# A change to a kernel

A Trainium2 kernel in raw Bass. Each change is traced through the code before it is run; then its result is given, and at the end why.

## The inputs

The reference program's inputs, by name, type and shape:

~~~text
L0_attn_x: float32 [1, 2048, 128]
L0_attn_Wq: float32 [128, 1024]
L0_attn_bq: float32 [1024]
L0_attn_Wk: float32 [128, 1024]
L0_attn_bk: float32 [1024]
L0_attn_Wv: float32 [128, 1024]
L0_attn_bv: float32 [1024]
L0_attn_Wo: float32 [1024, 128]
L0_attn_bo: float32 [128]
L0_ffn_ln1_w: float32 [128]
L0_ffn_ln2_w: float32 [128]
L0_ffn_Wq: float32 [128, 128]
L0_ffn_bq: float32 [128]
L0_ffn_Wk: float32 [128, 32]
L0_ffn_bk: float32 [32]
L0_ffn_Wv: float32 [128, 32]
L0_ffn_bv: float32 [32]
L0_ffn_qn_w: float32 [8]
L0_ffn_kn_w: float32 [8]
L0_ffn_Wg: float32 [8, 8]
L0_ffn_bg: float32 [8]
L0_ffn_Wo: float32 [128, 128]
L0_ffn_bo: float32 [128]
L0_ffn_Wr: float32 [128, 8]
L0_ffn_br: float32 [8]
L0_ffn_W1: float32 [8, 128, 512]
L0_ffn_b1: float32 [8, 512]
L0_ffn_W2: float32 [8, 256, 128]
L0_ffn_b2: float32 [8, 128]
L1_attn_norm_w: float32 [128]
L1_attn_in_proj_w: float32 [772, 128]
L1_attn_conv_w: float32 [256, 4]
L1_attn_conv_b: float32 [256]
L1_attn_A_log: float32 [4]
L1_attn_D: float32 [4]
L1_attn_dt_bias: float32 [4]
L1_attn_out_proj_w: float32 [128, 256]
L1_ffn_w1_w: float32 [512, 128]
L1_ffn_w1_s: float32 [512]
L1_ffn_w2_w: float32 [512, 128]
L1_ffn_w2_s: float32 [512]
L1_ffn_h1_w: float32 [512, 512]
L1_ffn_h1_s: float32 [512]
L1_ffn_h2_w: float32 [512, 512]
L1_ffn_h2_s: float32 [512]
L1_ffn_w3_w: float32 [128, 512]
L1_ffn_w3_s: float32 [128]
~~~

## The kernel

This version passes the check below. Parts that the changes do not touch are left out, as marked.

~~~python
from contextlib import ExitStack
import numpy as np
import concourse.bass as bass
import concourse.mybir as mybir
F32 = mybir.dt.float32
F32R = mybir.dt.float32r
I32, U32 = mybir.dt.int32, mybir.dt.uint32
BF16 = mybir.dt.bfloat16
ALU = mybir.AluOpType
ACT = mybir.ActivationFunctionType
X_AXIS = mybir.AxisListType.X
P = 128
T = 2048
D = 128
NT = T // P
TB = 512
NB = T // TB
TPB = TB // P
# ... lines 19 to 27 left out
DI, NH, PD = 256, 4, 64
KW = 4
MI = DI // P
FH = 512
FO = FH // P
# ... lines 33 to 42 left out
SBUFS, PBUFS = 3, 6
# ... lines 44 to 48 left out
    def mark(self, instruction):
        instruction.then_inc(self.sem, 1)
        self.n += 1
        return self.n
    def settle(self):
        self.eng.wait_ge(self.sem, self.n)
    def alone(self, instruction):
        self.mark(instruction)
        self.settle()
def over(ap, n):
    return ap.unsqueeze(len(ap.shape)).broadcast_to(list(ap.shape) + [n])
def product(pe, dst, w, x, start, stop):
    (wh, wl), (xh, xl) = w, x
    pe.matmul(dst, wh, xh, start=start, stop=False)
    pe.matmul(dst, wh, xl, start=False, stop=False)
    return pe.matmul(dst, wl, xh, start=False, stop=stop)
def along(ap, n):
    return ap.unsqueeze(1).broadcast_to([ap.shape[0], n] + list(ap.shape[1:]))
def build(nc, io, out):
    ctx = ExitStack()
    with ctx:
        def sb(name, cols, dt=F32, rows=P):
            return ctx.enter_context(nc.sbuf_tensor(name, [rows, cols], dt))
        def sem(name):
            return ctx.enter_context(nc.semaphore(name))
        res = sb("res", NT * D)[:, :].rearrange("p (i d) -> p i d", i=NT)
# ... lines 75 to 78 left out
        with ExitStack() as first_names:
            xn, xnT, row, r1, r2, r3 = (first_names.enter_context(nc.sbuf_tensor(name, [P, cols], F32))
# ... lines 81 to 93 left out
        w3s_bc = small[:, 384:512]
# ... lines 95 to 106 left out
        convw = row[:, 284:292].rearrange("p (m k) -> p m k", m=MI)
# ... lines 108 to 119 left out
        qkv = r2[:, 16384:17920].rearrange("p (b i c) -> p b i c", b=2, i=TPB)
        rot = r2[:, 17920:18560].rearrange("p (i h d) -> p i h d", i=TPB, d=QD)
        rot_a = r2[:, 18560:18880].rearrange("p (i d h) -> p i d h", i=TPB, d=4)
        rot_b = r2[:, 18880:19200].rearrange("p (i d h) -> p i d h", i=TPB, d=4)
        sq_first = r1[:, 0:640].rearrange("p (i d h) -> p i d h", i=TPB, d=QD)
        sq = r2[:, 18560:19200].rearrange("p (i d h) -> p i d h", i=TPB, d=QD)
# ... lines 126 to 144 left out
        kvb = r2[:, 20224:20480].rearrange("p (j c) -> p j c", j=HC)
# ... lines 146 to 169 left out
        homes = ((r1, 12352, 5), (r1, 13120, 7), (r2, 8192, TPB))
        h2_rows = [a[:, at + HOME * i:at + HOME * i + DT] for a, at, n in homes for i in range(n)]
        h2 = [a[:, 0:D] for a in h2_rows]
        token_columns = [a[:, at:at + HOME * n].rearrange("p (i c) -> p i c", i=n)[:, :, D]
                         for a, at, n in homes]
        w1f, w2f = r2[:, 16384:20480], xnT
# ... lines 176 to 205 left out
        ysb = r3[:, 0:SLOTS * D].rearrange("p (t d) -> p t d", t=SLOTS)
# ... lines 207 to 217 left out
        hs_ = r2[:, 10240:10240 + SLOTS * DT].rearrange("p (t d) -> p t d", t=SLOTS)
        xsh, xsl = r1r[:, 8192:8192 + SLOTS * D], r1r[:, 11136:11136 + SLOTS * D]
        athf = r2[:, 13312:13824].rearrange("p (b f) -> p b f", b=2)
        xsf = r1[:, 8192:8192 + AHEAD * D]
        inp = r2[:, 0:772]
        owT = r2[:, 772:1028].rearrange("p (m d) -> p m d", m=MI)
        f1 = r2[:, 1028:1540]
        f2 = r2[:, 1540:2052]
        fh1 = r2[:, 2052:4100].rearrange("p (k o) -> p k o", k=FO)
        fh2 = r2[:, 4100:6148].rearrange("p (k o) -> p k o", k=FO)
        f3 = r2[:, 6148:6660].rearrange("p (k d) -> p k d", k=FO)
        f12f, f12hf, f12lf = r2[:, 1028:2052], r2r[:, 18500:19524], r2r[:, 1028:2052]
# ... lines 230 to 234 left out
        fal = r2r[:, 6660:8708].rearrange("p (k t) -> p k t", k=FO)
        fbh = r2r[:, 14336:16384].rearrange("p (k t) -> p k t", k=FO)
        fbl = r2r[:, 8708:10756].rearrange("p (k t) -> p k t", k=FO)
        xnTh, xnTl = xnr[:, :], r2r[:, 12292:14340]
        FSPLIT = [(f12f, f12hf, f12lf)] + [(fh2[:, k, :], fh2h[k], fh2l[:, k, :]) for k in range(FO)] + [(fh1, fh1h, fh1l)]
# ... lines 240 to 246 stand in the diff
        cdiag = r2[:, 14336:15360].rearrange("p (m k j) -> p m k j", m=MI, k=KW)
        ctap = r3[:, 7024:8048].rearrange("p (m k j) -> p m k j", m=MI, k=KW)
        ctaph, ctapl = (r2r[:, 14336 + a:15360 + a].rearrange("p (m k j) -> p m k j", m=MI, k=KW) for a in (0, 1024))
        inh = r3r[:, 9216:9732]
        wzh, wCh, wBh, wBdh = inh[:, 0:256], inh[:, 256:384], inh[:, 384:512], inh[:, 384:516]
# ... lines 252 to 255 left out
        btd = r2[:, 16388:18500].rearrange("p (i c) -> p i c", i=NT)
        z2 = r1[:, 0:4096].rearrange("p (m t) -> p m t", m=MI)
        xc = r1[:, 8200:12296].rearrange("p (m t) -> p m t", m=MI)
# ... lines 259 to 266 left out
        thc = r3[:, c0 + 256:c0 + 1280].rearrange("p (m t) -> p m t", m=MI)
        fc = [r3[:, k0 + 512:k0 + 1024], r3[:, k0 + 1024:k0 + 1536], xnT[:, 1024:1536], xnT[:, 1536:2048]]
# ... lines 269 to 277 left out
        ed = r3[:, c0 + 256:c0 + 1280].rearrange("p (b h t) -> p b h t", b=2, h=NH)
        ec = r3[:, c0 + 1280:c0 + 2304].rearrange("p (b h t) -> p b h t", b=2, h=NH)
        mm = r3[:, c0 + 2304:c0 + 3328].rearrange("p (b h t) -> p b h t", b=2, h=NH)
        cs = r3[:, c0 + 3328:c0 + 4352].rearrange("p (b h t) -> p b h t", b=2, h=NH)
        dtx = r3[:, c0 + 4352:c0 + 4864].rearrange("p (b h d) -> p b h d", b=2, h=NH)
        dtw = r3[:, c0 + 4864:c0 + 5376].rearrange("p (b h d) -> p b h d", b=2, h=NH)
        hst = r3[:, c0 + 5376:c0 + 5632].rearrange("p (h d) -> p h d", h=NH)
        yg = r3[:, c0 + 5632:c0 + 6144].rearrange("p (b m t) -> p b m t", b=2, m=MI)
        ps = ctx.enter_context(nc.psum_tensor("ps", [P, 8, 512], F32))
        vw_rows = nc.dram_tensor("summary_value_rows", (HEADS * NC, D), F32, kind="Internal").ap()
        hbuf = nc.dram_tensor("rows_by_expert", (ROWS, DT), F32, kind="Internal").ap()
        bias_dram = nc.dram_tensor("bias_parts", (3, 5 * E, P), BF16, kind="Internal").ap()
        tbuf = nc.dram_tensor("rows_by_token", (1 + T + SLOTS * P, D), F32, kind="Internal").ap()
# ... lines 291 to 400 left out
        s_ce = sem("chunk_exponentials")
        s_cm = sem("chunk_operands_from_pool")
        s_cx = sem("chunk_operands_from_dve")
        s_cy = sem("chunk_outputs")
        s_cg = sem("chunk_gated")
        s_ch = sem("chunk_state_ready")
        s_co = sem("chunk_projected")
        s_ca = sem("chunk_added")
# ... lines 409 to 417 left out
        s_f4 = sem("ffn_down_products")
        s_fr = sem("ffn_scaled")
# ... lines 420 to 426 left out
        s_fin = sem("result_ready")
        s_zth = sem("z_tanh")
        s_xc = sem("convolution_silu")
        s_cst = sem("chunk_state_products")
        s_out = sem("result_stored")
# ... lines 432 to 507 left out
        PROJ = ([("XS", 0)] + early(0) + [("XS", 1)] + late(0)[:2] + early(1) + [("XS", 2)] + late(0)[2:3] + early(2)
                + [("XS", 3)] + late(0)[3:] + early(3) + [("T", 0)] + late(1) + [("T", 1)] + late(2) + late(3)
                + [("T", 2), ("T", 3), ("A", 0)])
# ... lines 511 to 526 left out
        NCH = NT
        FFN_PE = [("UP", 0, o) for o in range(FO)]
        for b in range(NB):
# ... lines 530 to 532 left out
            FFN_PE += [("DOWN", b, 0)]
# ... lines 534 to 541 left out
        def ffn_bank(what, b, o, part=0):
            return FFN_BANKS[what, b, o][part][0]
# ... lines 544 to 547 left out
        res_flat = res.rearrange("p i d -> p (i d)")
# ... lines 549 to 552 left out
        def _(sp):
            def block_loaded(q):
                sp.dma_start(res[:, 4 * q:4 * q + 4, :],
# ... lines 556 to 571 left out
            for dst, name in ((bq0, "a_bq"), (bk0, "a_bk"), (bv0, "a_bv")):
                sp.dma_start(dst, io[name]).then_inc(s_w0, 16)
            sp.dma_start(cmask, io["cmask"]).then_inc(s_w0, 16)
            sp.dma_start(bo0_bc, io["a_bo"].broadcast_to([P, D])).then_inc(s_w0, 16)
# ... lines 576 to 578 left out
            for dst, name in ((wo, "f_Wo"), (wr, "f_Wr"), (ln2, "f_ln2"), (bgc, "f_bgc")):
                sp.dma_start(dst, io[name]).then_inc(s_wrest, 16)
            for dst, name, n in ((bo_bc, "f_bo", D), (br_bc, "f_br", E), (rank, "rank", E)):
                sp.dma_start(dst, io[name].broadcast_to([P, n])).then_inc(s_wrest, 16)
            sp.dma_start(row[:, 284:292], io["s_convw"]).then_inc(s_convw, 16)
            def spread_keys(b, groups=range(NKV)):
                sp.wait_ge(s_kc, b + 1)
                for g in groups:
                    for j in range(REP):
                        sp.dma_start(kst[32 * j:32 * j + 32, g, b * TB:b * TB + TB].bitcast(F32),
# ... lines 589 to 607 left out
            def blanked(pieces):
                for c in pieces:
                    sp.wait_ge(s_exp, 2 * BLANK_AT[c])
                    sp.dma_start(hbuf[TB * c:TB * c + TB, :].rearrange("(p r) d -> p (r d)", p=P), zeros
# ... lines 612 to 640 left out
            for dst, name in ((inp, "s_inT"), (f1, "g_w1T"), (f2, "g_w2T"),
                              (normw, "s_norm"), (convb, "s_convb"), (d2, "s_D"),
                              (w1s, "g_w1s"), (w2s, "g_w2s"), (h1s, "g_h1s"), (h2s, "g_h2s")):
                sp.dma_start(dst, io[name]).then_inc(s_l1w, 16)
            sp.dma_start(owT, io["s_outT"].rearrange("(m p) d -> p m d", p=P)).then_inc(s_l1w, 16)
            for dst, name in ((fh1, "g_h1T"), (fh2, "g_h2T"), (f3, "g_w3T")):
                sp.dma_start(dst, io[name].rearrange("(k p) o -> p k o", p=P)).then_inc(s_l1w, 16)
            for dst, name, n in ((dtb, "s_dtb", NH), (alog, "s_Alog", NH), (w3s_bc, "g_w3s", D)):
                sp.dma_start(dst, io[name].broadcast_to([P, n])).then_inc(s_l1w, 16)
# ... lines 650 to 652 left out
            for t in range(AHEAD, SLOTS):
                r = ahead[t - AHEAD] if t < AHEAD + 2 * GROUP else first_row(t)
                sp.dma_start(hs_[:, t, :], hbuf[bass.ds(r, P), :]).then_inc(s_hs[(t - AHEAD) // GROUP], 16)
            sp.wait_ge(s_ysc, 16 * SLOTS)
            for q in range(NB):
                sp.dma_start(tg[:, TPB * q:TPB * q + TPB, :],
# ... lines 659 to 667 stand in the diff
            pool.memset(wg, 0.0).then_inc(s_pad, 1)
            pool.wait_ge(s_pad, 1)
            step.alone(pool.memset(vp[:, :, :, :], 0.0))
            for g in range(NKV):
                at = (QD + 1) * (g % 2) + QD
                step.mark(pool.memset(vp[:, :, g, at:at + 1], 1.0))
                step.settle()
            pool.sem_inc(s_vp, 1)
            pool.wait_ge(s_const, 16)
            at = slice(0, 32)
            step.alone(pool.tensor_copy(selk[at].rearrange("p (j y) -> p j y", j=REP), along(ident[at, at], REP)))
            pool.sem_inc(s_sel, 1)
# ... lines 680 to 686 left out
            for k in DIAG:
# ... lines 688 to 694 left out
                for n in (2 * k, 2 * k + 1):
                    pool.wait_ge(s_exp, n + 1)
                    blk = probs[:, n % PBUFS, :, off:off + P]
                    pool.affine_select(blk, blk, [[0, 2], [1, P]], ALU.is_ge, nothing, base=0,
# ... lines 699 to 708 left out
            for i in range(NT - TPB, NT):
                rows_scattered(i)
                pool.sem_inc(s_pace, 1)
# ... lines 712 to 716 left out
            pool.memset(hst, 0.0).then_inc(s_ch, 1)
            for b in range(NB):
                pool.wait_ge(s_xn2, TPB * (b + 1))
                blk = slice(TPB * b, TPB * b + TPB)
                pool.tensor_tensor(res[:, blk, :], res[:, blk, :], xn[:, blk, :], ALU.add).then_inc(s_xnd, 1)
# ... lines 722 to 725 left out
            for i in range(NCH):
                b = i % 2
                if i >= 2:
                    pool.wait_ge(s_cy, i - 1)
                pool.wait_ge(s_ce, 2 * i + 1)
# ... lines 731 to 736 stand in the diff
        def _(act):
            step = Steps(act, s_a)
            def block_roots(b):
                at = slice(TPB * b, TPB * b + TPB)
                act.wait_ge(s_var, 2 * b + 1)
# ... lines 742 to 744 left out
            def features_copied(b):
                act.wait_ge(s_xnT, b + 1)
                act.activation(xnT[:, b * TB:b * TB + TB], ps[:, b, :], ACT.Copy).then_inc(s_xnTc, 1)
# ... lines 748 to 767 left out
            act.activation(kst[:, 0, 0:TB], ps[:, 1, :], ACT.Copy).then_inc(s_skc, 1)
# ... lines 769 to 790 left out
            def first_rows_copied(t):
                act.wait_ge(s_dn, t + 1)
                at = P * (t % 2)
                act.activation(ysb[:, t, :], ps[:, 6, at:at + D], ACT.Copy).then_inc(s_yev, 1)
            for k in range(LAST_STEP + 1):
                for n in (2 * k, 2 * k + 1):
# ... lines 797 to 803 left out
                    act.activation(probs[:, n % PBUFS, :, off:TB], ps[:, b:b + 2, off:TB], ACT.Exp
                                   ).then_inc(s_exp, 1)
                if k in SUMM_EXP:
                    u = SUMM_EXP[k]
                    act.wait_ge(s_sub, u + 1)
                    blk = sc[:, u % 2, :, 0:summ_chunks(summ_tile(u)[0])]
                    act.activation(blk, blk, ACT.Exp).then_inc(s_ex, 1)
# ... lines 811 to 844 left out
            for step_ in range(AHEAD, SLOTS + 2):
# ... lines 846 to 850 left out
                if step_ >= AHEAD + 2:
                    t = step_ - 2
                    act.wait_ge(s_dn, t + 1)
                    act.activation(ysb[:, t, :], ps[:, 6 + t % 2, 0:D], ACT.Copy).then_inc(s_yev, 1)
# ... lines 855 to 873 left out
            def xs_high(b):
                act.wait_ge(s_pj, proj_done("XS", b))
                act.activation(xsTh[:, PAD + b * TB:PAD + b * TB + TB], ps[:, proj_bank("XS", b), :], ACT.Copy
                               ).then_inc(s_xsTh, 1)
            def tokens_read(b):
                for k in range(2):
                    act.wait_ge(s_pj, proj_done(f"D{k}", b))
                    act.activation(btd[:, TPB * b + 2 * k:TPB * b + 2 * k + 2, :],
                                   ps[:, proj_bank(f"D{k}", b), 0:264].rearrange("p (i c) -> p i c", c=132), ACT.Copy
                                   ).then_inc(s_pja, 1)
            def states_read(b):
                for what, dst in (("C", CT), ("B", BT)):
# ... lines 886 to 905 left out
            def xn_high(b):
                act.wait_ge(s_pj, proj_done("T", b))
# ... lines 908 to 955 left out
            def last_gelu(b, o):
                act.wait_ge(s_f3, FO * b + o + 1)
                if b:
                    act.wait_ge(s_f4, b)
                act.activation(fc[o], ps[:, ffn_bank("MID2", b, o), :], ACT.Gelu, scale=h2s[:, o:o + 1]
                               ).then_inc(s_fg3, 1)
            def decays(i):
                b = i % 2
                act.wait_ge(s_cd, NH * (i + 1))
                act.activation(ed[:, b], ed[:, b], ACT.Exp).then_inc(s_ce, 1)
                act.wait_ge(s_c1, i + 1)
                if i >= 2:
                    act.wait_ge(s_cm, 2 * (i - 1))
                    act.wait_ge(s_ch, i)
                act.activation(ec[:, b], ps[:, 1, :].rearrange("p (h t) -> p h t", h=NH), ACT.Exp).then_inc(s_ce, 1)
# ... lines 971 to 992 left out
        def _(pe):
# ... lines 994 to 1038 left out
            def first_up(t):
                e = expert_of[t] = pe.value_load(expert_i[0:1, t:t + 1], min_val=0, max_val=E - 1)
                dst = ps[:, 2 + t % 2, :]
# ... lines 1042 to 1056 left out
            def first_down(t):
                e = expert_of[t]
                dst = ps[:, 6, P * (t % 2):P * (t % 2) + D]
# ... lines 1060 to 1266 left out
            for step_ in range(AHEAD, SLOTS + 2):
                if step_ < SLOTS:
# ... lines 1269 to 1271 left out
                    dst = ps[:, 2 + t % 2, :]
# ... lines 1273 to 1275 left out
                    pe.matmul(dst, pick[0:STACK, t:t + 1].broadcast_to([STACK, P]), biases[:, 0:2 * HID],
                              start=True, stop=False)
                    pe.matmul(dst, xsh[:, x], w1h[:, cols_], start=False, stop=False)
                    pe.matmul(dst, xsh[:, x], w1l[:, cols_], start=False, stop=False)
                    pe.matmul(dst, xsl[:, x], w1h[:, cols_], start=False, stop=True).then_inc(s_up, 1)
# ... lines 1281 to 1283 left out
                if step_ >= AHEAD + 2:
                    t = step_ - 2
                    e = expert_of[t]
                    dst = ps[:, 6 + t % 2, 0:D]
                    pe.wait_ge(s_amh, t + 1)
                    pe.wait_ge(s_yev, t - 1)
                    pe.matmul(dst, pick[0:STACK, t:t + 1].broadcast_to([STACK, P]), biases[:, 2 * HID:],
                              start=True, stop=False)
                    for c in range(FC):
                        m = pe.matmul(dst, athf[:, t % 2, P * c:P * c + P], w2f[:, bass.ds(e * (FC * D) + c * D, D)],
                                      start=False, stop=(c == FC - 1))
                    m.then_inc(s_dn, 1)
                if AHEAD + 1 <= step_ <= SLOTS:
# ... lines 1297 to 1300 left out
                    else:
                        pe.wait_ge(s_amh, AHEAD)
                        pe.wait_ge(s_tap, MI)
# ... lines 1304 to 1313 left out
            pe.wait_ge(s_tap, MI + 2)
            pe.wait_ge(s_flo, FO + 3)
            def bank_free(unit):
                for bank, before in FFN_BANKS[unit]:
                    if before is None:
                        continue
# ... lines 1320 to 1326 left out
                    else:
                        pe.wait_ge(s_fr, b + 1)
            def up(b, o):
                bank_free(("UP", b, o))
                x = (xnTh[:, b * TB:b * TB + TB], xnTl[:, b * TB:b * TB + TB])
                for i in range(2):
                    cols_ = slice(FH * i + P * o, FH * i + P * o + P)
                    m = product(pe, ps[:, ffn_bank("UP", b, o, i), :], (f12hf[:, cols_], f12lf[:, cols_]), x,
                                start=True, stop=True)
                m.then_inc(s_fu, 1)
            for what, b in PROJ:
                if (what, b) == ("T", 2):
                    pe.wait_ge(s_fs, 1)
                    pe.wait_ge(s_z2, 2 * NB)
                    pe.wait_ge(s_pjv, dve_read("T", 0))
# ... lines 1342 to 1354 left out
                x = (xsTh[:, PAD + b * TB:PAD + b * TB + TB], xsTl[:, PAD + b * TB:PAD + b * TB + TB])
# ... lines 1356 to 1375 left out
                elif what in ("c0", "c1"):
                    m_ = int(what[1])
                    for k in range(KW):
                        at = slice(b * TB + k, b * TB + k + TB)
                        m = product(pe, ps[:, bank, :], (ctaph[:, m_, k, :], ctapl[:, m_, k, :]),
                                    (xsTh[:, at], xsTl[:, at]), start=(k == 0), stop=(k == KW - 1))
                    m.then_inc(s_pj, 1)
                elif what == "T":
# ... lines 1384 to 1387 left out
                else:
                    pe.wait_ge(s_av, 1)
                    pe.matmul(ps[:, bank, 0:NT * NH], tri, av.rearrange("p i h -> p (i h)"), start=True, stop=True)
                    pe.matmul(ps[:, bank, P:2 * P], av2.rearrange("p r i h -> p (r i h)"), tri, start=True, stop=True
                              ).then_inc(s_pj, 1)
            def middle(b, o):
# ... lines 1394 to 1397 left out
                for k in range(FO):
                    pe.wait_ge(s_fal, FO * b + k + 1)
                    m = product(pe, ps[:, ffn_bank("MID1", b, o), :], (fh1h[:, k, out_cols], fh1l[:, k, out_cols]),
                                (fah[:, k, :], fal[:, k, :]), start=(k == 0), stop=(k == FO - 1))
                m.then_inc(s_f2, 1)
            def last(b, o):
                bank_free(("MID2", b, o))
                out_cols = slice(P * o, P * o + P)
                for k in range(FO):
                    pe.wait_ge(s_fbl, FO * b + k + 1)
                    m = product(pe, ps[:, ffn_bank("MID2", b, o), :], (fh2h[k][:, out_cols], fh2l[:, k, out_cols]),
                                (fbh[:, k, :], fbl[:, k, :]), start=(k == 0), stop=(k == FO - 1))
                m.then_inc(s_f3, 1)
            def down(b):
# ... lines 1412 to 1420 stand in the diff
                    pe.wait_ge(s_cx, 2 * i)
                    pe.wait_ge(s_ce, 2 * i)
                toks = slice(P * i, P * i + P)
                pe.matmul(ps[:, 0, 0:P], BT[:, toks], CT[:, toks], start=True, stop=True)
                for m_ in range(MI):
                    pe.transpose(ps[:, 0, P + P * m_:2 * P + P * m_], xc[:, m_, toks], ident)
                for half in range(2):
                    m = pe.matmul(ps[:, 1, 2 * P * half:2 * P * half + 2 * P].rearrange("p (h t) -> p h t", h=2),
                                  chunk_row[:, i:i + 1].broadcast_to([P, P]), cum_rows[half], start=True, stop=True)
                m.then_inc(s_c1, 1)
            def state(i):
                b = i % 2
                pe.wait_ge(s_cm, 2 * i + 2)
                pe.wait_ge(s_cx, 2 * i + 2)
# ... lines 1435 to 1445 stand in the diff
                    pe.wait_ge(s_ca, i)
                for m_ in range(MI):
                    m = pe.matmul(ps[:, 3, 0:D], yg[:, i % 2, m_, :], owT[:, m_, :],
                                  start=(m_ == 0), stop=(m_ == MI - 1))
                m.then_inc(s_co, 1)
            def chunk_units(s):
                if s % 2:
                    state(s // 2)
                    if s // 2 + 1 < NCH:
                        chunk(s // 2 + 1)
                elif s:
                    projected(s // 2 - 1)
# ... lines 1458 to 1465 left out
            for b in range(NB):
# ... lines 1467 to 1472 left out
                for o in range(FO):
                    last(b, o)
                    if o == FO - 1:
                        chunk_units(SLOT(b, FO + o))
                    if b < NB - 1:
                        up(b + 1, o)
# ... lines 1479 to 1485 stand in the diff
            def statistics(b):
                dve.wait_ge(s_x[b], 16)
                for i in range(TPB * b, TPB * b + TPB):
                    step.mark(dve.bn_stats(stats[:, i, :], res[:, i, :]))
                step.settle()
# ... lines 1491 to 1493 left out
            def normed(b):
# ... lines 1495 to 1497 left out
                for i in range(TPB * b, TPB * b + TPB):
                    dve.tensor_scalar(xn[:, i, :], res[:, i, :], mv[:, i, 0:1], rstd[:, i:i + 1],
# ... lines 1500 to 1534 left out
            def values_placed(b):
# ... lines 1536 to 1541 left out
                dve.sem_inc(s_vp, 1)
# ... lines 1543 to 1554 left out
            def keys_split(b, pieces=range(2)):
                flat = rot.rearrange("p i h d -> p (i h) d")
                if 0 in pieces:
# ... lines 1558 to 1560 left out
                    step.alone(dve.tensor_tensor(flat, flat, over(inverse_, QD), ALU.mult))
# ... lines 1562 to 1570 left out
                dve.sem_inc(s_ksplit, 1)
            def split(b):
# ... lines 1573 to 1577 left out
                dve.sem_inc(s_split, 1)
# ... lines 1579 to 1602 left out
            dve.tensor_copy(qst[:, 0, 0:TB], ps[:, 0, :]).then_inc(s_sqc, 1)
# ... lines 1604 to 1616 left out
            def head_roots(b, piece):
                v, y, y_bits, t = ssq[:, b], rr[:, b], rr[:, b].bitcast(I32), r2[:, 18560:18640]
# ... lines 1619 to 1626 left out
            def tokens_numbered():
# ... lines 1628 to 1634 left out
                step.alone(dve.tensor_scalar(rows_left, rows_left, float(T), None, ALU.add))
                step.alone(dve.tensor_scalar(unused, tile_no, float(P), rows_left, ALU.mult, ALU.add))
            def tokens_of_slots(tiles_of):
                at = slice(tiles_of.start, tiles_of.stop)
                step.alone(dve.scalar_tensor_tensor(lead_t[:, at], hs_[:, at, D], 0.0, unused[:, at], ALU.is_equal, ALU.mult))
                dve.tensor_tensor(token_u[:, at], lead_t[:, at], hs_[:, at, D], ALU.add).then_inc(s_tok, 1)
# ... lines 1641 to 1714 left out
            def bias_split(piece):
                if not piece:
                    step.alone(dve.memset(biases, 0.0))
                    dve.sem_inc(s_biasz, 1)
                    return
                rest = bias_rows if piece == 1 else bias_rest
                for q in (range(0, 1), range(1, 3))[piece - 1]:
# ... lines 1722 to 1725 left out
                    dve.sem_inc(s_bpart, 1)
# ... lines 1727 to 1761 left out
            def taps_on_diagonals(m):
# ... lines 1763 to 1766 left out
                if m == MI - 1:
                    dve.sem_inc(s_diag, 1)
# ... lines 1769 to 1787 left out
            for _, kind, n in events:
# ... lines 1789 to 1794 left out
                if kind == 2:
                    w = summ_chunks(summ_tile(n)[0])
                    blk = sc[:, n % 2, :, 0:w]
# ... lines 1798 to 1800 left out
                    dve.tensor_tensor(pr[:, n % 2, 0:HEADS * w].rearrange("p (h c) -> p h c", h=HEADS), blk,
                                      over(ssm_[:, n % 2, :], w), ALU.mult).then_inc(s_pr, 1)
# ... lines 1803 to 1834 left out
                if kind == 6:
                    blk = slice(TPB * (n % NB), TPB * (n % NB) + TPB)
# ... lines 1837 to 1851 left out
                if kind == 11:
                    rows_scaled(range(2 * n, 2 * n + 2))
                    if 2 * n + 2 == NT - TPB:
                        dve.sem_inc(s_h2, 1)
# ... lines 1856 to 1875 left out
                if what == "GATE":
                    continue
                dve.wait_ge(s_mf, n + 1)
                bank = ps[:, SHARED, :]
                if what == "SCORE":
                    m, i = summ_tile(which)
                    u, w = which, summ_chunks(m)
                    blk = sc[:, u % 2, :, 0:w]
                    ended = sc[:, u % 2, :, w - NC // NB:w]
                    dve.tensor_tensor(blk, bank[:, 0:HEADS * w].rearrange("p (h c) -> p h c", h=HEADS),
                                      g0[:, :, 0:w], ALU.add).then_inc(s_mr, 1)
                    dve.wait_ge(s_mr, n + 1)
                    step.alone(dve.tensor_tensor(ended, ended, along(cmask[:, 8 * i:8 * i + 8], HEADS), ALU.add))
                    step.alone(dve.tensor_reduce(smx[:, u % 2, :], blk, X_AXIS, ALU.max))
                    dve.tensor_tensor(blk, blk, over(smx[:, u % 2, :], w), ALU.subtract).then_inc(s_sub, 1)
# ... lines 1891 to 1893 left out
                elif what == "OUTPUT":
                    tile = res[:, which, :]
                    dve.tensor_tensor(tile, tile, bank[:, 0:D], ALU.add).then_inc(s_mr, 1)
                elif what == "QKV":
# ... lines 1898 to 1902 left out
                    dve.sem_inc(s_mr, 1)
                elif what == "KEYS":
                    dve.wait_ge(s_krep, key_rows(which - 1))
                    step.alone(dve.tensor_copy(keysT, bank))
                    dve.sem_inc(s_kc, 1)
                    dve.sem_inc(s_mr, 1)
                elif what == "QUERIES":
                    b, g = which
                    dve.tensor_copy(qst[:, g, b * TB:b * TB + TB], bank).then_inc(s_mr, 1)
                elif what == "KV":
                    dve.wait_ge(s_pad, 2)
                    for src, bias_, bd, scale in ((0, bk0, kbd, HD ** -0.5), (256, bv0, vbd, 1.0)):
                        step.alone(dve.tensor_tensor(kvb, bank[:, src:src + 256].rearrange("p (j c) -> p j c", j=HC),
                                                     over(bias_, NC), ALU.add))
# ... lines 1917 to 1920 left out
                        dve.sem_inc(s_kbd, 1)
                    dve.sem_inc(s_mr, 1)
                elif what in ("GMAT", "G0", "VW"):
                    dst = {"GMAT": gmat, "G0": g0, "VW": vw}[what]
                    dve.tensor_copy(dst.rearrange("p a b -> p (a b)"), bank).then_inc(s_mr, 1)
                    if what == "VW":
                        dve.memset(zeros, 0.0).then_inc(s_blank, 1)
                elif what == "ATT":
# ... lines 1929 to 1935 left out
                    for odd in range(2):
                        g = 2 * a + odd
                        at = (QD + 1) * odd
                        step.mark(dve.tensor_tensor(
                            att[:, TPB * qb:TPB * qb + TPB, 32 * g:32 * g + 32].rearrange("p i (j d) -> p i j d", d=QD),
                            src[:, :, at:at + QD].rearrange("p (i j) d -> p i j d", i=TPB),
                            over(rden[:, odd, 0:NQ].rearrange("p (i j) -> p i j", i=TPB), QD), ALU.mult))
                    step.settle()
                    dve.sem_inc(s_mr, 1)
                elif what == "WO":
                    blk = xn[:, TPB * which:TPB * which + TPB, :]
                    dve.tensor_tensor(blk, blk, bank.rearrange("p (i d) -> p i d", d=D), ALU.add).then_inc(s_mr, 1)
# ... lines 1948 to 1958 left out
                    if which == NB - 1:
                        dve.sem_inc(s_var, 1)
                elif what in ("OT", "XT"):
                    dve.tensor_copy(oT, bank).then_inc(s_mr, 1)
                elif what == "BIAS":
                    step.alone(dve.tensor_copy(bias_rows[0:4 * E, :], bank[0:4 * E, 0:P]))
                    dve.sem_inc(s_mr, 1)
                elif what == "COUNT":
# ... lines 1967 to 1969 left out
                    dve.sem_inc(s_mr, 1)
# ... lines 1971 to 1979 left out
            dve.sem_inc(s_h2, 1)
# ... lines 1981 to 1986 left out
            step.mark(dve.tensor_tensor(over_ei, over(total, NT), along(thr, E), ALU.is_gt))
# ... lines 1988 to 1994 left out
            step.alone(dve.tensor_tensor(passed[:, at, 0:E - 1], along(ends[:, 0:E - 1], n), over(tile_no[:, 0:n], E - 1),
# ... lines 1996 to 1999 left out
            step.alone(dve.tensor_tensor(tiles_passed[:, at], passed[:, at, 0:E - 1], along(step_up[:, 0:E - 1], n),
# ... lines 2001 to 2017 left out
            def taps_scaled(m):
                if m == 0:
                    dve.wait_ge(s_diag, 2)
                dve.wait_ge(s_taprow, m + 1)
                dve.tensor_tensor(ctap[:, m], along(inp[:, DI + P * m:DI + P * m + P], KW),
                                  ps[:, TAP_BANK[m], :].rearrange("p (k j) -> p k j", k=KW), ALU.mult).then_inc(s_tap, 1)
            def scales_prepared():
# ... lines 2025 to 2030 stand in the diff
                step.settle()
                step.mark(dve.tensor_tensor(chunk_row, row_sums[:, 0:NT], row_sums[:, NT:2 * NT], ALU.add))
                dve.tensor_tensor(s12, w1sh, w2s, ALU.mult).then_inc(s_fs, 1)
            def residual_added(q):
                blk = slice(TPB * q, TPB * q + TPB)
                step.mark(dve.tensor_tensor(res[:, blk, :], res[:, blk, :], xn[:, blk, :], ALU.add))
            def input_low():
# ... lines 2038 to 2041 left out
                dve.sem_inc(s_inp, 1)
# ... lines 2043 to 2053 left out
            for m in range(MI):
                taps_scaled(m)
            for step_ in range(AHEAD, SLOTS + 1):
# ... lines 2057 to 2067 left out
                if step_ in (AHEAD + 7, AHEAD + 8):
                    dve.wait_ge(s_tap, MI)
# ... lines 2070 to 2077 left out
            def normalised(q):
                dve.wait_ge(s_yg[q], 16)
                blk = slice(TPB * q, TPB * q + TPB)
                step.alone(dve.tensor_tensor(res[:, blk, :], res[:, blk, :], tg[:, blk, :], ALU.add))
                for i in range(TPB * q, TPB * q + TPB):
                    step.mark(dve.bn_stats(stats[:, i, :], res[:, i, :]))
# ... lines 2084 to 2087 left out
                var = mv[:, blk, 1]
# ... lines 2089 to 2095 left out
                for i in range(TPB):
                    t = TPB * q + i
                    dve.tensor_scalar(xs[:, TPB * (q % 2) + i, :], res[:, t, :], mv[:, t, 0:1], inverse[:, q, 1, i:i + 1],
                                      ALU.subtract, ALU.mult).then_inc(s_xs, 1)
            def xs_low(b):
                dve.wait_ge(s_xsTh, b + 1)
                at = slice(PAD + b * TB, PAD + b * TB + TB)
                dve.tensor_tensor(xsTl[:, at], ps[:, proj_bank("XS", b), :], xsTh[:, at], ALU.subtract
                                  ).then_inc(s_pjv, 1)
            def centred(b):
                for t in range(TPB * b, TPB * b + TPB):
                    dve.tensor_scalar(xn[:, t, :], res[:, t, :], mv[:, t, 0:1], inverse[:, b, 0, t % TPB:t % TPB + 1],
                                      ALU.subtract, ALU.mult).then_inc(s_xn2, 1)
            def gated_z(b):
                toks = slice(b * TB, b * TB + TB)
# ... lines 2111 to 2114 left out
            def gated_c(b):
                toks = slice(b * TB, b * TB + TB)
# ... lines 2117 to 2119 left out
            def xn_low(b):
                dve.wait_ge(s_xnTh, b + 1)
                toks = slice(b * TB, b * TB + TB)
                dve.tensor_tensor(xnTl[:, toks], ps[:, proj_bank("T", b), :], xnTh[:, toks], ALU.subtract
                                  ).then_inc(s_pjv, 1)
            def up_gated(b, o):
# ... lines 2126 to 2129 left out
                dve.scalar_tensor_tensor(fa[:, o, :], fth[:, n % 2, :], 1.0, ps[:, ffn_bank("UP", b, o), :],
                                         ALU.add, ALU.mult).then_inc(s_fm, 1)
                dve.wait_ge(s_fm, n + 1)
                dve.scalar_tensor_tensor(fa[:, o, :], fa[:, o, :], s12[:, o:o + 1],
                                         ps[:, ffn_bank("UP", b, o, 1), :], ALU.mult, ALU.mult).then_inc(s_fg, 1)
# ... lines 2135 to 2143 left out
            step.alone(dve.tensor_tensor(du, btd[:, :, P:P + NH], along(dtb, NT), ALU.add))
# ... lines 2145 to 2156 left out
            step.alone(dve.scalar_tensor_tensor(av, dt, -1.0, along(ea, NT), ALU.mult, ALU.mult))
            dve.tensor_copy(av2, along(av.rearrange("p i h -> p (i h)"), 2).rearrange(
# ... lines 2159 to 2171 left out
            step.mark(dve.tensor_copy(cums, bank[:, 0:NT * NH].rearrange("p (i h) -> p i h", i=NT)))
# ... lines 2173 to 2178 left out
            for half in range(2):
                dve.tensor_tensor(cum_rows[half], along(cum_parts, 2), over(head_row[:, 2 * half:2 * half + 2], P),
# ... lines 2181 to 2188 left out
            def chunk_started(i):
                b = i % 2
                dve.wait_ge(s_c1, i + 1)
                if i >= 2:
                    dve.wait_ge(s_cm, 2 * (i - 1))
                    dve.wait_ge(s_cst, i - 1)
                for h in range(NH):
                    dve.tensor_scalar(ed[:, b, h, :], ps[:, 1, P * h:P * h + P], cums_f[:, NH * i + h:NH * i + h + 1],
                                      0.0, ALU.subtract, ALU.min).then_inc(s_cd, 1)
                dve.tensor_tensor(gm[:, b, :], ps[:, 0, 0:P], tri, ALU.mult).then_inc(s_cx, 1)
                step.mark(dve.tensor_tensor(dtx[:, b], ps[:, 0, P:P + DI].rearrange("p (h d) -> p h d", h=NH),
                                            over(dt_f[:, NH * i:NH * i + NH], PD), ALU.mult))
# ... lines 2201 to 2233 stand in the diff
            for o in range(1, FO):
                if o > 1:
                    up_gated(0, o)
                gated_low(0, o - 1)
            for b in range(NB):
                for o in range(2 * FO):
# ... lines 2240 to 2246 left out
                    if s % 2:
                        if s >= 3:
                            chunk_added(s // 2 - 1)
                        if o == 1 and b:
                            finished(b - 1)
# ... lines 2252 to 2258 left out
                    else:
                        state_carried(s // 2 - 1)
                        chunk_started(s // 2)
                        weighted(s // 2)
                    if o >= FO and b < NB - 1:
# ... lines 2264 to 2271 stand in the diff
    f = {k: np.asarray(v) for k, v in inputs.items()}
    row_ = lambda a: a.reshape(1, -1)
    cols = lambda a, n: a.reshape(n, P).T
    inT = f["L1_attn_in_proj_w"].T
    def heads_inner(q, k, v):
        qk = np.concatenate([q.reshape(-1, NQ, QD), k.reshape(-1, NKV, QD)], axis=1)
        return np.concatenate([qk.transpose(0, 2, 1).reshape(len(q), -1), v], axis=1)
    arrays = {
        "x": f["L0_attn_x"][0],
        "a_WqT": f["L0_attn_Wq"].T, "a_Wk": f["L0_attn_Wk"], "a_Wv": f["L0_attn_Wv"], "a_Wo": f["L0_attn_Wo"],
# ... lines 2282 to 2293 left out
        "s_inT": np.concatenate([inT[:, 0:2 * DI], inT[:, 2 * DI + P:2 * DI + 2 * P],
                                 inT[:, 2 * DI:2 * DI + P], inT[:, 2 * DI + 2 * P:]], axis=1),
        "s_convw": f["L1_attn_conv_w"].reshape(MI, P, KW).transpose(1, 0, 2).reshape(P, -1),
        "s_convb": cols(f["L1_attn_conv_b"], MI),
        "s_D": np.repeat(f["L1_attn_D"], PD).reshape(MI, P).T,
        "s_dtb": row_(f["L1_attn_dt_bias"]), "s_Alog": row_(f["L1_attn_A_log"]),
        "s_outT": f["L1_attn_out_proj_w"].T,
        "g_w1T": f["L1_ffn_w1_w"].T, "g_w2T": f["L1_ffn_w2_w"].T,
        "g_h1T": f["L1_ffn_h1_w"].T, "g_h2T": f["L1_ffn_h2_w"].T, "g_w3T": f["L1_ffn_w3_w"].T,
# ... lines 2303 to 2308 left out
    ang = np.arange(T, dtype=np.float32)[:, None] * inv[None, :]
# ... lines 2310 to 2320 left out
    out = nc.dram_tensor("out", (T, D), F32, kind="ExternalOutput").ap()
    build(nc, io, out)
    r = run_bass_kernel_spmd(nc, [{f"in_{k}": a for k, a in arrays.items()}], core_ids=[0])
    return r.results[0]["out"].reshape(1, T, D)
~~~

## The check

Each version is built for the chip and then run in the instruction-level simulator with its race detector on. The run must end, and the outputs must be finite and agree with the reference within bounds. A version can fail by a data race, a semaphore race, a deadlock, NaN or inf, wrong values, a read of memory that it has not written, or a refusal by the build. The simulator fills memory that was never written with NaN and refuses most reads of bytes that still belong to an earlier tile.

## Change 1, to the kernel above

~~~diff
--- before.py
+++ after.py
@@ -240,7 +240,6 @@
         fa = r2[:, 6660:8708].rearrange("p (k t) -> p k t", k=FO)
         fb = r2[:, 8708:10756].rearrange("p (k t) -> p k t", k=FO)
         fth = r2[:, 10756:11780].rearrange("p (b t) -> p b t", b=2)
-        fst = r2[:, 11780:12292].rearrange("p (i d) -> p i d", i=TPB)
         PAD = KW - 1
         xsTh, xsTl = r2r[:, 6660:6660 + PAD + T], r2r[:, 8711:8711 + PAD + T]
         xs = r2[:, 10762:11786].rearrange("p (i d) -> p i d", i=2 * TPB)
@@ -659,9 +658,12 @@
                              tbuf[1 + TB * q:1 + TB * q + TB, :].rearrange("(i p) d -> p i d", p=P)).then_inc(s_yg[q], 16)
             for b in range(NB):
                 sp.wait_ge(s_fin, b + 1)
-                sp.dma_start(out[TB * b:TB * b + TB, :].rearrange("(i p) d -> p i d", p=P),
-                             res[:, TPB * b:TPB * b + TPB, :]).then_inc(s_out, 16)
-            sp.wait_ge(s_out, 16 * NB)
+                n = TPB if b < NB - 1 else TPB - 1
+                sp.dma_start(out[TB * b:TB * b + P * n, :].rearrange("(i p) d -> p i d", p=P),
+                             res[:, TPB * b:TPB * b + n, :]).then_inc(s_out, 16)
+            sp.wait_ge(s_fin, NB + 1)
+            sp.dma_start(out[T - P:T, :], res[:, NT - 1, :]).then_inc(s_out, 16)
+            sp.wait_ge(s_out, 16 * (NB + 1))
         @block.gpsimd
         def _(pool):
             step = Steps(pool, s_g)
@@ -731,6 +733,9 @@
                 pool.wait_ge(s_cx, 2 * i + 1)
                 pool.tensor_tensor(mm[:, b], ed[:, b], along(gm[:, b, :], NH), ALU.mult).then_inc(s_cm, 1)
                 pool.wait_ge(s_ce, 2 * i + 2)
+                if not i:
+                    pool.sem_inc(s_cm, 1)
+                    continue
                 pool.tensor_tensor(cs[:, b], ec[:, b], along(CT[:, P * i:P * i + P], NH), ALU.mult
                                    ).then_inc(s_cm, 1)
         @block.scalar
@@ -1412,9 +1417,17 @@
                 bank_free(("DOWN", b, 0))
                 pe.wait_ge(s_fg3, FO * (b + 1))
                 for i in range(TPB):
+                    joined = TPB * b + i == NCH - 1
+                    dst = ps[:, ffn_bank("DOWN", b, 0), P * i:P * i + P]
                     for k in range(FO):
-                        m = pe.matmul(ps[:, ffn_bank("DOWN", b, 0), P * i:P * i + P], fc[k][:, P * i:P * i + P],
-                                      f3[:, k, :], start=(k == 0), stop=(k == FO - 1))
+                        m = pe.matmul(dst, fc[k][:, P * i:P * i + P], f3[:, k, :], start=(k == 0),
+                                      stop=(k == FO - 1 and not joined))
+                    if TPB * b + i == NCH - 2:
+                        m.then_inc(s_f4, 1)
+                if b == NB - 1:
+                    pe.wait_ge(s_cg, NCH)
+                    for m_ in range(MI):
+                        m = pe.matmul(dst, yg[:, (NCH - 1) % 2, m_, :], owT[:, m_, :], start=False, stop=(m_ == MI - 1))
                 m.then_inc(s_f4, 1)
             def chunk(i):
                 if i:
@@ -1435,11 +1448,13 @@
                 pe.wait_ge(s_ch, i + 1)
                 for h in range(NH):
                     dst = ps[PD * (h % 2):PD * (h % 2) + PD, 2, P * (h // 2):P * (h // 2) + P]
-                    pe.matmul(dst, dtx[:, b, h, :], mm[:, b, h, :], start=True, stop=False)
-                    m = pe.matmul(dst, hst[:, h, :], cs[:, b, h, :], start=False, stop=True)
+                    m = pe.matmul(dst, dtx[:, b, h, :], mm[:, b, h, :], start=True, stop=(i == 0))
+                    if i:
+                        m = pe.matmul(dst, hst[:, h, :], cs[:, b, h, :], start=False, stop=True)
                 m.then_inc(s_cy, 1)
-                pe.matmul(ps[:, 2, DI:2 * DI], btd[:, i, 0:P], dtw[:, b].rearrange("p h d -> p (h d)"),
-                          start=True, stop=True).then_inc(s_cst, 1)
+                if i < NCH - 1:
+                    pe.matmul(ps[:, 2, DI:2 * DI], btd[:, i, 0:P], dtw[:, b].rearrange("p h d -> p (h d)"),
+                              start=True, stop=True).then_inc(s_cst, 1)
             def projected(i):
                 pe.wait_ge(s_cg, i + 1)
                 if i:
@@ -1479,7 +1494,6 @@
                     if o < FO - 1:
                         chunk_units(SLOT(b, FO + o))
                 down(b)
-            projected(NCH - 1)
         @block.vector
         def _(dve):
             step = Steps(dve, s_v)
@@ -2025,6 +2039,7 @@
                 step.mark(dve.tensor_reduce(row_sums, ident.rearrange("p (q h) -> p q h", h=NH), X_AXIS, ALU.add))
                 step.mark(dve.tensor_reduce(head_row, ident.rearrange("p (q h) -> p h q", h=NH), X_AXIS, ALU.add))
                 step.mark(dve.tensor_scalar(owT, owT, 0.5, None, ALU.mult))
+                step.mark(dve.tensor_tensor(f3, f3, along(w3s_bc, FO), ALU.mult))
                 step.mark(dve.tensor_scalar(d2, d2, 0.5, None, ALU.mult))
                 step.mark(dve.tensor_scalar(hconvb, convb, 0.5, None, ALU.mult))
                 step.mark(dve.tensor_scalar(w1sh, w1s, 0.5, None, ALU.mult))
@@ -2201,33 +2216,40 @@
             def weighted(i):
                 b = i % 2
                 step.settle()
+                if i == NCH - 1:
+                    dve.sem_inc(s_cx, 1)
+                    return
                 dve.wait_ge(s_ce, 2 * i + 1)
                 dve.tensor_tensor(dtw[:, b], dtx[:, b], over(ed[:, b, :, P - 1], PD), ALU.mult).then_inc(s_cx, 1)
             def state_carried(i):
                 b = i % 2
-                dve.wait_ge(s_cst, i + 1)
-                dve.wait_ge(s_ce, 2 * i + 2)
-                step.mark(dve.tensor_tensor(hst, hst, over(ec[:, b, :, P - 1], PD), ALU.mult))
+                if i < NCH - 1:
+                    dve.wait_ge(s_cst, i + 1)
+                    dve.wait_ge(s_ce, 2 * i + 2)
+                    step.mark(dve.tensor_tensor(hst, hst, over(ec[:, b, :, P - 1], PD), ALU.mult))
+                else:
+                    dve.wait_ge(s_cy, NCH)
                 if i >= 2:
                     dve.wait_ge(s_co, i - 1)
                 for m_ in range(MI):
                     step.mark(dve.scalar_tensor_tensor(yg[:, b, m_, :], xc[:, m_, P * i:P * i + P], d2[:, m_:m_ + 1],
                                                        ps[:, 2, P * m_:P * m_ + P], ALU.mult, ALU.add))
                 step.settle()
-                dve.tensor_tensor(hst, hst, ps[:, 2, DI:2 * DI].rearrange("p (h d) -> p h d", h=NH), ALU.add
-                                  ).then_inc(s_ch, 1)
+                if i < NCH - 1:
+                    dve.tensor_tensor(hst, hst, ps[:, 2, DI:2 * DI].rearrange("p (h d) -> p h d", h=NH), ALU.add
+                                      ).then_inc(s_ch, 1)
                 dve.tensor_tensor(yg[:, b], yg[:, b], z2[:, :, P * i:P * i + P], ALU.mult).then_inc(s_cg, 1)
             def chunk_added(i):
                 dve.wait_ge(s_co, i + 1)
                 dve.tensor_tensor(res[:, i, :], res[:, i, :], ps[:, 3, 0:D], ALU.add).then_inc(s_ca, 1)
             def down_added(b):
                 dve.wait_ge(s_f4, b + 1)
-                dve.tensor_tensor(fst, ps[:, ffn_bank("DOWN", b, 0), :].rearrange("p (i d) -> p i d", i=TPB),
-                                  along(w3s_bc, TPB), ALU.mult).then_inc(s_fr, 1)
+                dve.wait_ge(s_ca, TPB * b + TPB - 1)
+                n = TPB if b < NB - 1 else TPB - 1
+                blk = res[:, TPB * b:TPB * b + n, :]
+                dve.tensor_tensor(blk, blk, ps[:, ffn_bank("DOWN", b, 0), 0:D * n].rearrange("p (i d) -> p i d", i=n),
+                                  ALU.add).then_inc(s_fr, 1)
                 dve.wait_ge(s_fr, b + 1)
-                dve.wait_ge(s_ca, TPB * b + TPB - 1)
-                blk = res[:, TPB * b:TPB * b + TPB, :]
-                step.alone(dve.tensor_tensor(blk, blk, fst, ALU.add))
             def finished(b):
                 dve.wait_ge(s_ca, TPB * (b + 1))
                 dve.sem_inc(s_fin, 1)
@@ -2264,8 +2286,10 @@
                         up_gated(b + 1, o - FO)
             state_carried(NCH - 1)
             down_added(NB - 1)
-            chunk_added(NCH - 1)
-            finished(NB - 1)
+            dve.sem_inc(s_fin, 1)
+            dve.wait_ge(s_f4, NB + 1)
+            dve.tensor_tensor(res[:, NT - 1, :], res[:, NT - 1, :], ps[:, ffn_bank("DOWN", NB - 1, 0), P * (TPB - 1):],
+                              ALU.add).then_inc(s_fin, 1)
 def kernel(**inputs):
     import concourse.bacc as bacc
     from concourse.bass_utils import run_bass_kernel_spmd
~~~

### Trace

1. The hunks, in order.
   - `fst` (r2 11780:12292) goes.
   - SP: the last block stores 3 tiles. Tile 15 is stored separately on `s_fin` 5, and `s_out` totals 80.
   - Pool: chunk 0 skips `cs` and does `sem_inc(s_cm)`.
   - PE `down`: the last tile's group stays open and gains two `yg`×`owT` matmuls. `s_f4` gets an extra increment after tile 14.
   - PE `state`: chunk 0 has no `hst` term, and chunk 15 has no state product or `s_cst`.
   - `projected(NCH - 1)` goes.
   - DVE: `f3` is multiplied by `w3s_bc`. `weighted(15)` only increments `s_cx`. `state_carried(15)` waits on `s_cy`. `down_added` adds PSUM straight into `res`. The tail adds tile 15.

2. `f3` scaling. `f3` is [128, 4, 128] and `along(w3s_bc, FO)` has the same shape, both in SBUF. Is it loaded by then? Both arrive by DMA on `s_l1w`, as does `owT`, which the passing `scales_prepared` already modifies. The wait itself is in left-out lines. Is it finished before PE reads it? The mark precedes `step.settle()`, which precedes the `s_fs` increment, and PE runs `pe.wait_ge(s_fs, 1)` before T 2, well before `down(0)`. `f3` is not in `FSPLIT`, so no split copy misses the factor. Scaling column d of `f3` equals the removed scaling of the product.

3. Chunk 0 on Pool. Can `s_cm` reach 2 early, since a sequencer increment may pass an unfinished engine instruction? The value 2 needs both the `mm` increment and the `sem_inc`, unless `mm(1)` contributes. `mm(1)` waits `s_cx` 3, which follows `s_c1` 2. PE issues `chunk(1)` only after `state(0)`, and `state(0)` waits `s_cm` 2. So 2 means `mm(0)` is done. `cs[:, 0]` is unwritten at chunk 0, but PE reads `cs` only under `if i:`. At i = 2 the code waits `s_cm` 2 and `s_cy` 1, as the counts allow.

4. Chunk 15 counts.
   - `s_cst` ends at 15. `state_carried(14)` needs 15 and `chunk_started(15)` needs 14.
   - `s_ch` is 1 from the memset plus 15 from i = 0..14, giving 16. `state(15)` needs 16.
   - `s_cx` is 31 from `gm`, then 32 from the `sem_inc` after `settle`. The settled `dtx` follows `gm` on DVE's strict FIFO, so 32 is sound.
   - `state_carried(15)` reads bank 2 after `s_cy` 16, and no later PE write to bank 2 is printed.
   - `yg` slot 1 was last read by `projected(13)`, and the wait `s_co` ≥ 14 covers it.

5. Deadlock at the end? PE runs `state(15)` inside `chunk_units` at o = FO-1, before `down(3)`. `down(3)` waits `s_cg` 16, which `state_carried(15)` gives after `s_cy` 16. `down_added(3)` waits `s_f4` 4 and `s_ca` 15. `s_f4` is 3 after blocks 0..2, 4 after tile 14, and 5 after the `yg` matmuls. `chunk_added(14)` gives `s_ca` 15 from `projected(14)`, which is still issued. For earlier blocks `s_fr` now follows the `s_ca` wait, but DVE's own earlier `chunk_added` supplies that count. No cycle appears.

6. Stores. For b = 3, `s_fin` reaches 4 by a `sem_inc` after `dve.wait_ge(s_fr, 4)`, so `res` tiles 12..14 are complete. Tile 15's add carries the fifth increment. `ps[:, bank, 384:]` and `res[:, 15, :]` are both [128, 128], and `out[T - P:T, :]` matches. Five DMAs of 16 give 80.

7. Values of the joined tile. `start=(k == 0)` opens columns 384:512, four `f3` products accumulate, and the `yg` matmuls use `start=False` on the same columns and quadrants. The Trainium skill's PSUM page says first_mm clears bits but not data, so columns 0:384 keep their finished sums. The result is ffn + projection, which DVE adds to `res`. That agrees with the removed path.

8. Can DVE read the DOWN bank while PE is writing it? PE's tail is: tile 14's last matmul, `s_f4` = 4, tile 15's four matmuls into columns 384:512, `pe.wait_ge(s_cg, NCH)`, two more matmuls into the same columns, `s_f4` = 5. DVE's tail is: `yg` multiply with `s_cg` = 16, `wait_ge(s_f4, 4)`, `wait_ge(s_ca, 15)`, then `tensor_tensor(blk, blk, ps[:, bank, 0:384], ...)`. Bytes 0:1536 of the bank are read and 1536:2048 are written, so no byte is shared. It is nevertheless one 2 KiB bank and all four quadrants.

9. Does anything order the two? The read needs only `s_f4` 4, which is raised before tile 15's first matmul. The `s_cg` 16 that releases the `yg` matmuls is raised by DVE's instruction just before the read, and PE does not wait for `s_fr` 4 there. So the two `yg` matmuls and the read start from the same event with no wait between them. Before the change, `s_f4` came after the bank's last matmul, and only then did DVE read it.

10. Do disjoint columns excuse this? The Trainium skill's PSUM page says a TensorE write and a VectorE read in one bank and quadrant collide even at disjoint columns, and that semaphores must guard by bank and quadrant. Elsewhere `ps[:, 6, P * (t % 2)...]` alternates two column ranges of one bank between PE and ACT, but its PE waits are left out, so whether that code overlaps is unsettled. The other printed hand-offs keep whole banks apart: `state_carried` waits `s_cst` before touching bank 2, and the later rows use banks 6 and 7.

11. Weighing. Counts, values, shapes and the deadlock question close. The remaining fault is the unordered PE write and DVE read of the last DOWN bank, present in the dependence graph on every schedule. If the detector compares bytes alone, the columns are disjoint and the version would pass, which is a real possibility. The forecast is a race reported as a PSUM bank conflict in `down_added(NB - 1)`.

Verdict before the run: it fails with a data race (chance of passing: 43 in 100).

### Result

The version failed with a data race.

~~~text
PsumBankConflict: PSUM bank conflict (core 0): DVE READ(ps) and the earlier PE WRITE(ps) both use PSUM bank 7, partitions 0-31, and nothing orders them: the earlier instruction is PE instruction #2932 and engine DVE is only synchronized with PE instructions through #2926.
Prior Instruction I-7873 :  PE Matmult out=[dt.float32@ps_set+3968:[[4096, 128], [1, 128]]] in=[dt.float32@r2_set+900:[[20480, 128], [1, 128]], dt.float32@r3_set+9600:[[10080, 128], [1, 128]]] start_tensor_calc=False stop_tensor_calc=True tile_size=(128, 128) tile_position=(0, 0)  update:S[ffn_down_products]++1
Current Instruction I-9910 : DVE TensorTensor wait:S[chunk_added]>=15 out=[dt.float32@res_set+1536:[[2048, 128], [1, 384]]] in=[dt.float32@res_set+1536:[[2048, 128], [1, 384]], dt.float32@ps_set+3584:[[4096, 128], [1, 384]]] op=AluOpType.add  update:S[ffn_scaled]++1
~~~

## Trying a fix

Steps 8 to 10 found it: PE #2932 is the second `yg` matmul, writing bank 7 at column 384, while `down_added(NB - 1)` is synchronized only through #2926, tile 14's last. Tile 15 needs another bank; bank 3, released by `s_ca` 15, keeps the early read.

~~~diff
--- before.py
+++ after.py
@@ -1419,5 +1419,7 @@
                 for i in range(TPB):
                     joined = TPB * b + i == NCH - 1
-                    dst = ps[:, ffn_bank("DOWN", b, 0), P * i:P * i + P]
+                    dst = ps[:, 3, 0:D] if joined else ps[:, ffn_bank("DOWN", b, 0), P * i:P * i + P]
+                    if joined:
+                        pe.wait_ge(s_ca, NCH - 1)
                     for k in range(FO):
                         m = pe.matmul(dst, fc[k][:, P * i:P * i + P], f3[:, k, :], start=(k == 0),
@@ -2289,5 +2291,5 @@
             dve.sem_inc(s_fin, 1)
             dve.wait_ge(s_f4, NB + 1)
-            dve.tensor_tensor(res[:, NT - 1, :], res[:, NT - 1, :], ps[:, ffn_bank("DOWN", NB - 1, 0), P * (TPB - 1):],
+            dve.tensor_tensor(res[:, NT - 1, :], res[:, NT - 1, :], ps[:, 3, 0:D],
                               ALU.add).then_inc(s_fin, 1)
 def kernel(**inputs):
~~~

After `s_f4` 4 no PE write to bank 7 remains, and DVE reads bank 3 only after `s_f4` 5. PE waits for `chunk_added(14)`, the last earlier reader of bank 3, as the removed `projected(15)` did; that add needs only `projected(14)`, so no cycle is seen. All six matmuls share one group. The residual risk is a left-out use of bank 3 or a fault that the first report hid. Chance of passing: 90 in 100.

The patched version passed the check.

The run confirms that tile 15 in bank 3 ends the conflict; the patched version was not run on a chip. The patch cures the fault and keeps the early add and store; tile 15's four `f3` products now also wait for `s_ca` 15. "Tile 15 needs another bank" is too strong: waiting for `s_f4` 5 before the bank 7 read would also order them. "Last earlier reader of bank 3" rests partly on left-out lines.

## Why change 1 failed

The rule that decides is PSUM exclusion per bank and quadrant, which the Trainium skill's PSUM page gives and the message applies. Before the change, `s_f4` rose only after a DOWN bank's last matmul, and tile 15's projection had `ps[:, 3, 0:D]` to itself.

That page measured TensorE-write against VectorE-read collisions even at disjoint columns, so on a chip the run is at risk when the two overlap (not run).

The trace in hindsight. The forecast was right. Steps 8 and 9 decided it: no byte is shared, the bank is, and `s_f4` 4 comes before the bank's last six matmuls.

One step has a false part. Step 10 says "`state_carried` waits `s_cst` before touching bank 2"; that holds for chunks 0 to 14, and chunk 15 waits `s_cy` 16, as step 4 has it.

The result settles the doubt in step 11, "If the detector compares bytes alone": it tracks banks. The patched version's pass bears out that the counts and the deadlock question close, as step 11 had it.

Steps 2, 5 and 10 rest partly on left-out lines: the `s_l1w` wait, `SLOT` with the place of the `down_added` calls, and the PE waits around bank 6.

To carry over. When a change raises a semaphore before a PSUM bank's last matmul so that another engine may read part of it, check the remaining matmuls by bank and quadrant: disjoint columns give no protection.
